# A change to a kernel

A Trainium2 kernel in raw Bass. Each change is traced through the code before it is run; then its result is given, and at the end why.

## The inputs

From the reference program:

~~~python
kernel_name = 'mk_dlrm_tower_d1_rec_r8_64a30c'
~~~

The reference program's inputs, by name, type and shape:

~~~text
r_dense_features: float32 [2048, 128]
ids: int32 [2048, 26]
tbl_0: float32 [1000, 128]
tbl_1: float32 [1250, 128]
tbl_2: float32 [1000, 128]
tbl_3: float32 [125000, 128]
tbl_4: float32 [1250, 128]
tbl_5: float32 [12500, 128]
tbl_6: float32 [1000, 128]
tbl_7: float32 [1000, 128]
tbl_8: float32 [12500, 128]
tbl_9: float32 [12500, 128]
tbl_10: float32 [1250, 128]
tbl_11: float32 [1250, 128]
tbl_12: float32 [1000, 128]
tbl_13: float32 [1000, 128]
tbl_14: float32 [12500, 128]
tbl_15: float32 [1250, 128]
tbl_16: float32 [12500, 128]
tbl_17: float32 [12500, 128]
tbl_18: float32 [1000, 128]
tbl_19: float32 [12500, 128]
tbl_20: float32 [1000, 128]
tbl_21: float32 [12500, 128]
tbl_22: float32 [1000, 128]
tbl_23: float32 [1000, 128]
tbl_24: float32 [1000, 128]
tbl_25: float32 [1000, 128]
W_top1: float32 [607, 512]
b_top1: float32 [512]
W_top2: float32 [512, 256]
b_top2: float32 [256]
W_top3: float32 [256, 1]
~~~

## The kernel

This version passes the check below.

~~~python
from contextlib import ExitStack
import numpy as np
import concourse.bass as bass
import concourse.mybir as mybir
ALU = mybir.AluOpType
ACT = mybir.ActivationFunctionType
F32 = mybir.dt.float32
F32R = mybir.dt.float32r
I32 = mybir.dt.int32
P = 128
TABLES = 26
FIELDS = TABLES + 1
COLS = FIELDS - 1
PAIRS = FIELDS * (FIELDS - 1) // 2
CHUNKS = 3
PC = PAIRS // CHUNKS
TILES = 16
UNITS = TILES // 2
UNIT = 2 * P
QUAD = 4
GROUPS = P // QUAD
BATCH = 8
BATCHES = GROUPS // BATCH
PAIR = 2
HALF = P // 2
USED = HALF + PAIR * FIELDS
CHOICE = [25, 24, 23, 22, 20, 18, 13, 12, 7]
PER_UNIT = [9] * 8
NS = len(CHOICE)
SELECTED_ROWS = 1000
CELLS = 8
PADDED_ROWS = P * CELLS
TABLE_OF = [None] + [t for t in range(TABLES) if t not in CHOICE] + CHOICE[::-1]
def gathered(T):
    return TABLES - PER_UNIT[T // 2]
def lots(T):
    return [list(range(f, min(f + 4, gathered(T) + 1))) for f in range(1, gathered(T) + 1, 4)]
FIRST_ROW = [sum(gathered(t) for t in range(T)) for T in range(TILES + 1)]
FIRST_LOT = [sum(len(lots(t)) for t in range(T)) for T in range(TILES + 1)]
LOT_OF_ROW = [FIRST_LOT[T] + n for T in range(TILES) for n, lot in enumerate(lots(T)) for f in lot]
NL = max(len(lots(T)) for T in range(TILES))
FIRST_SPREAD = [sum(PER_UNIT[:u]) for u in range(UNITS + 1)]
SPLIT_FIRST = [1, 3, 5, 7]
SPLIT_ORDER = SPLIT_FIRST + [k for k in range(NS) if k not in SPLIT_FIRST]
GRAM_ROOMS = 3
SLOTS = 8
LOT_AT = {4: [0, 2, 4, 6], 5: [0, 2, 3, 5, 6], 6: [0, 1, 3, 4, 6, 7]}
PART = 4
TABLE_PARTS = CELLS // PART
WINDOW = 2 * SLOTS - 1
ROWS_RING = 40
ET_RING = 4
IDS_RING = 4
PARTS_RING = 3
X_RING = 4
L1, L2 = 4, 2
PIECES = L1 + L2 + 1
SHARED_FROM = 13
def cells_before(u, w):
    return min(PER_UNIT[u] * CELLS, PER_UNIT[u] * CELLS * w // WINDOW)
def parts_by(u, w):
    return min(PER_UNIT[u] * TABLE_PARTS, cells_before(u, w) // PART + PARTS_RING)
def window_of(s, m):
    return (s + 1) // 2, m + SLOTS * ((s + 1) % 2)
def lots_at(s, m):
    return [n for n, at in enumerate(LOT_AT[len(lots(s))]) if at == m] if s < TILES else []
def batches_at(m):
    return {0: (0, 1), 2: (2, 3)}.get(m, ())
PIECE_AT = {}
for _T in range(TILES - 3):
    for _p in range(PIECES):
        PIECE_AT.setdefault((_T + 2, _p + 1), []).append((_T, _p))
for _p, _m in enumerate([1, 1, 2, 2, 3, 3, 4]):
    PIECE_AT.setdefault((TILES - 1, _m), []).append((TILES - 3, _p))
for _p in range(PIECES):
    PIECE_AT.setdefault((TILES, SLOTS - 1), []).append((TILES - 2, _p))
def run_width(f):
    return COLS if f == 0 else COLS // 2
def pair_loads():
    loads, at = [], 0
    for f in range(FIELDS - 1):
        width, c, row = run_width(f), at // PC, at % PC
        assert row + width <= PC
        if loads and loads[-1][2:4] == [width, c]:
            loads[-1][1] += 1
        else:
            loads.append([f, 1, width, c, row])
        at += width
    assert at == PAIRS
    return loads
LOADS = pair_loads()
def pair_order():
    field = [0] + [1 + t for t in TABLE_OF[1:]]
    order = []
    for f in range(FIELDS - 1):
        for cell in range(f * FIELDS, f * FIELDS + run_width(f)):
            a, b = sorted((field[cell // COLS], field[cell % COLS + 1]))
            order.append(a * (2 * FIELDS - a - 1) // 2 + b - a - 1)
    return order
def reference_order():
    assert sorted(pair_order()) == list(range(PAIRS))
    return pair_order()
def dlrm_tower(nc, xT_in, ids_rows, ids_cols, tables, W_top1, b_top1, W_top2, b_top2, W_top3, out):
    N1, N2 = W_top1.shape[1], W_top2.shape[1]
    assert N1 == L1 * P and N2 == L2 * P and W_top1.shape[0] == 2 * P + PAIRS
    assert all(tables[t].shape[0] == PADDED_ROWS for t in CHOICE)
    out_v = out.rearrange("(p t) o -> p (t o)", p=P)
    gram_dram = nc.dram_tensor("gram_dram", [TILES, FIELDS * COLS, P], F32, kind="Internal").ap()
    with ExitStack() as ctx:
        def sb(name, shape, dt=F32):
            return ctx.enter_context(nc.sbuf_tensor(name, shape, dt))
        def pb(name, shape):
            return ctx.enter_context(nc.psum_tensor(name, shape, F32))
        def sem(name):
            return ctx.enter_context(nc.semaphore(name))
        ids = sb("ids", [P, TILES, TABLES], I32)
        ids_spread = sb("ids_spread", [P, IDS_RING, UNIT], I32)
        row_int = sb("row_int", [P, CELLS], I32)
        row_of = sb("row_of", [P, CELLS])
        ident = sb("ident", [P, P])
        table_hi = sb("table_hi", [P, NS, CELLS, P], F32R)
        table_lo = sb("table_lo", [P, NS, CELLS, P], F32R)
        rows = sb("rows", [P, ROWS_RING, P])
        onehot = sb("onehot", [P, PARTS_RING, PART, UNIT], F32R)
        eT = sb("eT", [P, ET_RING, GROUPS, QUAD, FIELDS])
        gram = sb("gram", [P, 2, PAIR, COLS, GROUPS])
        xT = sb("xT", [P, X_RING, UNIT])
        pairs = sb("pairs", [P, 2, CHUNKS, UNIT])
        w1d = sb("w1d", [P, N1])
        w1p = sb("w1p", [P, CHUNKS, N1])
        w2 = sb("w2", [P, L1, N2])
        w3 = sb("w3", [P, L2])
        b1 = sb("b1", [P, L1])
        b2 = sb("b2", [P, L2])
        h1T = sb("h1T", [P, L1, UNIT])
        h2T = sb("h2T", [P, L2, UNIT])
        y_all = sb("y_all", [P, TILES])
        rooms = [flat[:, k * CELLS * P:(k + 1) * CELLS * P] for flat, count in (
                     (gram[:, :, :, :, :].rearrange("p b i g q -> p (b i g q)"), GRAM_ROOMS),
                     (eT[:, 2:4, :, :, :].rearrange("p t q i f -> p (t q i f)"), 6)) for k in range(count)]
        raws = [rooms[SPLIT_ORDER.index(k)] for k in range(NS)]
        w1x = h1T[:, :, :].rearrange("p c s -> p (c s)").rearrange("p (h n) -> p h n", h=2)
        turned = [pb(f"turned{i}", [P, 4, P]) for i in range(2)]
        product = [pb(f"product{i}", [P, 512]) for i in range(2)]
        layer_ps = [pb(f"layer_ps{i}", [P, 512]) for i in range(2)]
        chosen_ps = [pb(f"chosen_ps{i}", [P, 512]) for i in range(2)]
        ids_in = sem("ids_in")
        spread_in = [sem(f"spread_in{i}") for i in range(IDS_RING)]
        raw_in = [sem(f"raw_in{k}") for k in range(NS)]
        x_in = [sem(f"x_in{i}") for i in range(X_RING)]
        w_in = sem("w_in")
        ident_clear = sem("ident_clear")
        ident_ready = sem("ident_ready")
        row_int_ready = sem("row_int_ready")
        row_of_ready = sem("row_of_ready")
        table_hi_ready = sem("table_hi_ready")
        table_lo_ready = sem("table_lo_ready")
        w1d_ready = sem("w1d_ready")
        landed = [[sem(f"landed{i}_{n}") for n in range(NL)] for i in range(3)]
        lots_turned = sem("lots_turned")
        lots_out = sem("lots_out")
        parts_made = sem("parts_made")
        parts_used = sem("parts_used")
        chosen_out = sem("chosen_out")
        dense_filled = sem("dense_filled")
        products_ready = sem("products_ready")
        products_out = [sem("products_out_dve"), sem("products_out_act")]
        gram_stored = [sem(f"gram_stored{i}") for i in range(2)]
        pairs_in = [sem(f"pairs_in{i}") for i in range(4)]
        layer_ready = sem("layer_ready")
        layer_out = sem("layer_out")
        out_done = sem("out_done")
        WEIGHTS = 7
        def copier(T, m):
            return 0 if T >= SHARED_FROM and m % 2 else 1
        def copied(who, T, m):
            last = T * BATCHES + m
            return sum(copier(n // BATCHES, n % BATCHES) == who for n in range(last + 1))
        def stored(T):
            return 16 * QUAD * (T // 2 + 1)
        block = ctx.enter_context(nc.Block())
        @block.sync
        def _(sp):
            def load_spread(u, k):
                i = FIRST_SPREAD[u] + k
                if i >= IDS_RING:
                    sp.wait_ge(parts_made, TABLE_PARTS * (i - IDS_RING + 1))
                sp.dma_start(ids_spread[:, i % IDS_RING, :],
                             ids_rows[k:k + 1, u * UNIT:(u + 1) * UNIT].partition_broadcast(P))\
                  .then_inc(spread_in[i % IDS_RING], 16)
            def load_table(k):
                sp.dma_start(raws[k], tables[CHOICE[k]].rearrange("(p c) d -> p (c d)", p=P))\
                  .then_inc(raw_in[k], 16)
            def load_x(u):
                if u >= X_RING:
                    sp.wait_ge(layer_ready, PIECES * (2 * (u - X_RING) + 1) + L1)
                sp.dma_start(xT[:, u % X_RING, :], xT_in[:, u * UNIT:(u + 1) * UNIT])\
                  .then_inc(x_in[u % X_RING], 16)
            def store(T):
                for who in range(2):
                    if copied(who, T, BATCHES - 1):
                        sp.wait_ge(products_out[who], copied(who, T, BATCHES - 1))
                cells = gram_dram[T].rearrange("(f g) (i q) -> i f g q", g=COLS, i=QUAD)
                for i in range(QUAD if T < TILES - 1 else QUAD // 2):
                    at = HALF * (i // PAIR) + FIELDS * (i % PAIR)
                    sp.dma_start(cells[i], gram[at:at + FIELDS, T % 2, i % PAIR, :, :])\
                      .then_inc(gram_stored[T % 2], 16)
            def bring_back(T):
                u = T // 2
                if T >= 4:
                    sp.wait_ge(layer_ready, PIECES * (T - 4) + L1)
                sp.wait_ge(gram_stored[T % 2], stored(T))
                for f0, fields, width, c, row in LOADS if T < TILES - 1 else LOADS[0::2]:
                    sp.dma_start(pairs[row:row + fields * width, u % 2, c, (T % 2) * P:(T % 2 + 1) * P],
                                 gram_dram[T][f0 * FIELDS:f0 * FIELDS + max(width, fields * FIELDS), :]
                                 .rearrange("(f w) s -> f w s", f=fields)[:, 0:width])\
                      .then_inc(pairs_in[T % 4], 16)
            sp.dma_start(ids[:, :, :], ids_cols).then_inc(ids_in, 16)
            load_spread(0, 0)
            load_table(0)
            load_spread(0, 1)
            load_table(1)
            load_spread(0, 2)
            load_spread(0, 3)
            load_table(2)
            load_x(0)
            for k in range(3, NS):
                load_table(k)
                if k + 1 < PER_UNIT[0]:
                    load_spread(0, k + 1)
            load_x(1)
            for k in range(3):
                load_spread(1, k)
            sp.dma_start(w1x[:, 0, :], W_top1[0:P, :]).then_inc(w_in, 16)
            sp.dma_start(w1x[:, 1, :], W_top1[P + PAIRS:2 * P + PAIRS, :]).then_inc(w_in, 16)
            sp.dma_start(w1p[0:PC, :, :], W_top1[P:P + PAIRS, :].rearrange("(c p) n -> p c n", p=PC))\
              .then_inc(w_in, 16)
            sp.dma_start(w2[:, :, :], W_top2.rearrange("(c p) n -> p c n", p=P)).then_inc(w_in, 16)
            sp.dma_start(w3[:, :], W_top3.rearrange("(c p) o -> p (c o)", p=P),
                         allow_slow_non_contiguous=True).then_inc(w_in, 16)
            sp.dma_start(b1[:, :], b_top1.rearrange("(c p) -> p c", p=P),
                         allow_slow_non_contiguous=True).then_inc(w_in, 16)
            sp.dma_start(b2[:, :], b_top2.rearrange("(c p) -> p c", p=P),
                         allow_slow_non_contiguous=True).then_inc(w_in, 16)
            load_x(2)
            load_x(3)
            for s in range(1, TILES + 1):
                if s % 2 == 1 and X_RING <= (s + 3) // 2 < UNITS:
                    load_x((s + 3) // 2)
                u, half = (s + 1) // 2, s % 2 == 0
                ahead = [] if u >= UNITS else [(u, k) for k in range(3, PER_UNIT[u])] if not half else \
                    [(u + 1, k) for k in range(3)] if u + 1 < UNITS else []
                cut = 2 if half else 3
                for u, k in ahead[:cut]:
                    load_spread(u, k)
                store(s - 1)
                if not half:
                    for u, k in ahead[cut:-1]:
                        load_spread(u, k)
                bring_back(s - 1)
                for u, k in ahead[cut:] if half else ahead[cut:][-1:]:
                    load_spread(u, k)
            sp.wait_ge(layer_out, PIECES * TILES)
            sp.dma_start(out_v, y_all[:, :]).then_inc(out_done, 16)
            sp.wait_ge(out_done, 16)
        @block.gpsimd
        def _(pool):
            nc.gpsimd.iota(row_int[:, :], pattern=[[1, CELLS]], base=0, channel_multiplier=CELLS)\
              .then_inc(row_int_ready, 1)
            nc.gpsimd.memset(ident[:, :], 0.0).then_inc(ident_clear, 1)
            pool.wait_ge(ident_clear, 1)
            nc.gpsimd.affine_select(out=ident[:, :], in_=ident[:, :], compare_op=ALU.not_equal, fill=1.0,
                                    base=0, pattern=[[-1, P]], channel_multiplier=1).then_inc(ident_ready, 1)
            pool.wait_ge(ids_in, 16)
            for T in range(TILES):
                for n, lot in enumerate(lots(T)):
                    for f in lot:
                        at = FIRST_ROW[T] + f - 1
                        if at >= ROWS_RING:
                            pool.wait_ge(lots_turned, LOT_OF_ROW[at - ROWS_RING] + 1)
                        nc.gpsimd.indirect_dma_start(
                            out=rows[:, at % ROWS_RING, :], out_offset=None, in_=tables[TABLE_OF[f]],
                            in_offset=bass.IndirectOffsetOnAxis(
                                ap=ids[:, T, TABLE_OF[f]:TABLE_OF[f] + 1], axis=0),
                        ).then_inc(landed[T % 3][n], 16)
        @block.vector
        def _(dve):
            dve.wait_ge(row_int_ready, 1)
            nc.vector.tensor_copy(row_of[:, :], row_int[:, :]).then_inc(row_of_ready, 1)
            dve.wait_ge(row_of_ready, 1)
            def make_part(u, h):
                i, at = FIRST_SPREAD[u] + h // TABLE_PARTS, FIRST_SPREAD[u] * TABLE_PARTS + h
                if h % TABLE_PARTS == 0:
                    dve.wait_ge(spread_in[i % IDS_RING], 16 * (i // IDS_RING + 1))
                if at >= PARTS_RING:
                    dve.wait_ge(parts_used, at - PARTS_RING + 1)
                for j in range(PART):
                    c = PART * (h % TABLE_PARTS) + j
                    made = nc.vector.tensor_scalar(onehot[:, at % PARTS_RING, j, :], ids_spread[:, i % IDS_RING, :],
                                                   row_of[:, c:c + 1], None, ALU.is_equal)
                made.then_inc(parts_made, 1)
            def lower_part(k):
                dve.wait_ge(table_hi_ready, SPLIT_ORDER.index(k) + 1)
                nc.vector.tensor_tensor(table_lo[:, k, :, :].rearrange("p c d -> p (c d)"),
                                        raws[k][:, :],
                                        table_hi[:, k, :, :].rearrange("p c d -> p (c d)").bitcast(F32),
                                        ALU.subtract).then_inc(table_lo_ready, 1)
            def copy_products(T, m):
                at = T * BATCHES + m
                if m < 2 and T >= 2:
                    dve.wait_ge(gram_stored[T % 2], stored(T - 2))
                dve.wait_ge(products_ready, at + 1)
                nc.vector.tensor_copy(
                    gram[0:USED, T % 2, :, :, m * BATCH:(m + 1) * BATCH].rearrange("p i g k -> p k (i g)"),
                    product[m % 2][0:USED, 0:BATCH * PAIR * COLS].rearrange("p (k c) -> p k c", k=BATCH))\
                  .then_inc(products_out[0], 1)
            def layer(job, p):
                first = job % 2 * P
                bank = layer_ps[(PIECES * job + p) % 2]
                if job == 0 and p == 0:
                    dve.wait_ge(w1d_ready, 1)
                dve.wait_ge(layer_ready, PIECES * job + p + 1)
                if p < L1:
                    nc.vector.tensor_scalar(h1T[:, p, first:first + P], bank[:, 0:P], b1[:, p:p + 1], 0.0,
                                            ALU.add, ALU.max).then_inc(layer_out, 1)
                elif p < L1 + L2:
                    nc.vector.tensor_scalar(h2T[:, p - L1, first:first + P], bank[:, 0:P], b2[:, p - L1:p - L1 + 1],
                                            0.0, ALU.add, ALU.max).then_inc(layer_out, 1)
                else:
                    nc.vector.tensor_copy(y_all[:, job:job + 1], bank[:, 0:1]).then_inc(layer_out, 1)
            for k in range(NS):
                make_part(0, 2 * k)
                if k in SPLIT_FIRST:
                    lower_part(k)
                make_part(0, 2 * k + 1)
            for n, k in enumerate(SPLIT_ORDER[len(SPLIT_FIRST):]):
                lower_part(k)
                if n < PARTS_RING:
                    make_part(1, n)
            for s in range(1, TILES + 1):
                if s == 2:
                    dve.wait_ge(w_in, 16 * WEIGHTS)
                    nc.vector.tensor_tensor(w1d[:, :], w1x[:, 0, :], w1x[:, 1, :], ALU.add).then_inc(w1d_ready, 1)
                for m in range(SLOTS):
                    for n in batches_at(m):
                        if copier(s - 1, n) == 0:
                            copy_products(s - 1, n)
                    u, w = window_of(s, m)
                    if u < UNITS and 0 < w < WINDOW:
                        for h in range(parts_by(u, w - 1), parts_by(u, w)):
                            make_part(u, h)
                    if u + 1 < UNITS and w == WINDOW:
                        for h in range(PARTS_RING):
                            make_part(u + 1, h)
                    for job, p in PIECE_AT.get((s, m), []):
                        layer(job, p)
            for p in range(PIECES):
                layer(TILES - 1, p)
        @block.scalar
        def _(act):
            def upper_part(k):
                act.wait_ge(raw_in[k], 16)
                nc.scalar.copy(table_hi[:, k, :, :].rearrange("p c d -> p (c d)"), raws[k][:, :])\
                  .then_inc(table_hi_ready, 1)
            def free(T):
                if T >= ET_RING:
                    act.wait_ge(products_ready, BATCHES * (T - ET_RING + 1))
            def copy_lot(T, n):
                L, f0, k = FIRST_LOT[T] + n, lots(T)[n][0], len(lots(T)[n])
                if n == 0:
                    free(T)
                act.wait_ge(lots_turned, L + 1)
                nc.scalar.copy(eT[:, T % ET_RING, :, :, f0:f0 + k].rearrange("p q i f -> p i q f"),
                               turned[L % 2][:, 0:k, :].rearrange("p f (i q) -> p i q f", i=QUAD))\
                  .then_inc(lots_out, 1)
            def copy_chosen(u, k):
                i, t = FIRST_SPREAD[u] + k, 2 * u % ET_RING
                if k == 0:
                    free(2 * u + 1)
                    if u == 1:
                        act.wait_ge(table_lo_ready, NS)
                act.wait_ge(parts_used, TABLE_PARTS * (i + 1))
                nc.scalar.copy(eT[:, t:t + 2, :, :, FIELDS - 1 - k].rearrange("p t q i -> p t i q"),
                               chosen_ps[i % 2][:, 0:UNIT].rearrange("p (t i q) -> p t i q", t=2, i=QUAD))\
                  .then_inc(chosen_out, 1)
            def copy_dense(u):
                t = 2 * u % ET_RING
                act.wait_ge(x_in[u % X_RING], 16 * (u // X_RING + 1))
                free(2 * u + 1)
                nc.scalar.copy(eT[:, t:t + 2, :, :, 0].rearrange("p t q i -> p t i q"),
                               xT[:, u % X_RING, :].rearrange("p (t i q) -> p t i q", t=2, i=QUAD))\
                  .then_inc(dense_filled, 1)
            def copy_products(T, m):
                at = T * BATCHES + m
                if T == 0 and m == 0:
                    act.wait_ge(table_lo_ready, GRAM_ROOMS)
                if m < 2 and T >= 2:
                    act.wait_ge(gram_stored[T % 2], stored(T - 2))
                act.wait_ge(products_ready, at + 1)
                nc.scalar.copy(
                    gram[0:USED, T % 2, :, :, m * BATCH:(m + 1) * BATCH].rearrange("p i g k -> p k (i g)"),
                    product[m % 2][0:USED, 0:BATCH * PAIR * COLS].rearrange("p (k c) -> p k c", k=BATCH))\
                  .then_inc(products_out[1], 1)
            def finish_products():
                T = TILES - 1
                act.wait_ge(products_out[0], copied(0, T, BATCHES - 1))
                act.wait_ge(products_out[1], copied(1, T, BATCHES - 1))
                cells = gram_dram[T].rearrange("(f g) (i q) -> i f g q", g=COLS, i=QUAD)
                for i in range(QUAD // 2, QUAD):
                    at = HALF * (i // PAIR) + FIELDS * (i % PAIR)
                    act.dma_start(cells[i], gram[at:at + FIELDS, T % 2, i % PAIR, :, :])\
                       .then_inc(gram_stored[T % 2], 16)
                act.wait_ge(layer_ready, PIECES * (T - 4) + L1)
                act.wait_ge(gram_stored[T % 2], stored(T))
                for f0, fields, width, c, row in LOADS[1::2]:
                    act.dma_start(pairs[row:row + fields * width, T // 2 % 2, c, T % 2 * P:(T % 2 + 1) * P],
                                  gram_dram[T][f0 * FIELDS:f0 * FIELDS + max(width, fields * FIELDS), :]
                                  .rearrange("(f w) s -> f w s", f=fields)[:, 0:width])\
                       .then_inc(pairs_in[T % 4], 16)
            upper_part(1)
            for k in range(NS):
                copy_chosen(0, k)
                if k in EARLY_LOTS:
                    copy_lot(0, EARLY_LOTS[k])
                for n in {0: [3], 2: [5], 4: [7], 6: [0], 7: [2], 8: [4, 6, 8]}.get(k, []):
                    upper_part(n)
            copy_dense(0)
            for s in range(1, TILES + 1):
                for m in range(SLOTS):
                    for n in batches_at(m):
                        if copier(s - 1, n) == 1:
                            copy_products(s - 1, n)
                    for n in lots_at(s, m):
                        copy_lot(s, n)
                    u, w = window_of(s, m)
                    if u < UNITS and w < WINDOW:
                        for k in range(cells_before(u, w) // CELLS, cells_before(u, w + 1) // CELLS):
                            copy_chosen(u, k)
                    if s % 2 == 1 and m == 1 and u < UNITS:
                        copy_dense(u)
            finish_products()
        @block.tensor
        def _(pe):
            def select(u, cells):
                for q in cells:
                    k, c = divmod(q, CELLS)
                    i = FIRST_SPREAD[u] + k
                    at = FIRST_SPREAD[u] * TABLE_PARTS + q // PART
                    whole = u == 0 and k not in SPLIT_FIRST
                    if c == 0:
                        if whole:
                            pe.wait_ge(raw_in[k], 16)
                        elif u <= 1:
                            pe.wait_ge(table_hi_ready, SPLIT_ORDER.index(k) + 1)
                            pe.wait_ge(table_lo_ready, SPLIT_ORDER.index(k) + 1)
                        if i >= 2:
                            pe.wait_ge(chosen_out, i - 1)
                    if q % PART == 0:
                        pe.wait_ge(parts_made, at + 1)
                    hot = onehot[:, at % PARTS_RING, q % PART, :]
                    if whole:
                        last = nc.tensor.matmul(chosen_ps[i % 2][:, 0:UNIT], raws[k][:, c * P:(c + 1) * P],
                                                hot.bitcast(F32), start=(c == 0), stop=(c == CELLS - 1))
                    else:
                        nc.tensor.matmul(chosen_ps[i % 2][:, 0:UNIT], table_hi[:, k, c, :], hot,
                                         start=(c == 0), stop=False)
                        last = nc.tensor.matmul(chosen_ps[i % 2][:, 0:UNIT], table_lo[:, k, c, :], hot,
                                                start=False, stop=(c == CELLS - 1))
                    if q % PART == PART - 1:
                        last.then_inc(parts_used, 1)
            def transpose_lot(T, n):
                L, lot = FIRST_LOT[T] + n, lots(T)[n]
                pe.wait_ge(landed[T % 3][n], 16 * sum(len(lots(t)[n]) for t in range(T % 3, T + 1, 3) if n < len(lots(t))))
                if L >= 2:
                    pe.wait_ge(lots_out, L - 1)
                for k, f in enumerate(lot):
                    last = nc.tensor.transpose(turned[L % 2][:, k, :], rows[:, (FIRST_ROW[T] + f - 1) % ROWS_RING, :],
                                               ident[:, :])
                last.then_inc(lots_turned, 1)
            def multiply(T, m):
                at = T * BATCHES + m
                if m == 0:
                    pe.wait_ge(lots_out, FIRST_LOT[T + 1])
                    pe.wait_ge(chosen_out, FIRST_SPREAD[T // 2 + 1])
                    pe.wait_ge(dense_filled, T // 2 + 1)
                if at >= 2:
                    who = copier((at - 2) // BATCHES, (at - 2) % BATCHES)
                    pe.wait_ge(products_out[who], copied(who, (at - 2) // BATCHES, (at - 2) % BATCHES))
                for k in range(BATCH):
                    q = m * BATCH + k
                    for half in range(QUAD // PAIR):
                        first = half * PAIR
                        last = nc.tensor.matmul(product[m % 2][half * HALF:half * HALF + PAIR * FIELDS,
                                                               k * PAIR * COLS:(k + 1) * PAIR * COLS],
                                                eT[:, T % ET_RING, q, first:first + PAIR, :].rearrange("p i f -> p (i f)"),
                                                eT[:, T % ET_RING, q, first:first + PAIR, 1:FIELDS],
                                                start=True, stop=True, tile_position=(0, half * HALF))
                last.then_inc(products_ready, 1)
            def layer(job, p):
                u, first = job // 2, job % 2 * P
                j = PIECES * job + p
                bank = layer_ps[j % 2]
                if j >= 2:
                    pe.wait_ge(layer_out, j - 1)
                if p < L1:
                    if j == 0:
                        pe.wait_ge(w_in, 16 * WEIGHTS)
                        pe.wait_ge(w1d_ready, 1)
                    nc.tensor.matmul(bank[:, 0:P], w1d[:, p * P:(p + 1) * P],
                                     xT[:, u % X_RING, first:first + P], start=True, stop=False)
                    if p == 0:
                        pe.wait_ge(pairs_in[job % 4], 16 * len(LOADS) * (job // 4 + 1))
                    for c in range(CHUNKS):
                        last = nc.tensor.matmul(bank[:, 0:P], w1p[0:PC, c, p * P:(p + 1) * P],
                                                pairs[0:PC, u % 2, c, first:first + P],
                                                start=False, stop=(c == CHUNKS - 1))
                elif p < L1 + L2:
                    pe.wait_ge(layer_out, PIECES * job + L1)
                    for c in range(L1):
                        last = nc.tensor.matmul(bank[:, 0:P], w2[:, c, (p - L1) * P:(p - L1 + 1) * P],
                                                h1T[:, c, first:first + P], start=(c == 0), stop=(c == L1 - 1))
                else:
                    pe.wait_ge(layer_out, PIECES * job + L1 + L2)
                    for c in range(L2):
                        last = nc.tensor.matmul(bank[:, 0:1], h2T[:, c, first:first + P], w3[:, c:c + 1],
                                                start=(c == 0), stop=(c == L2 - 1))
                last.then_inc(layer_ready, 1)
            pe.wait_ge(ident_ready, 1)
            for bank in product:
                for k in range(4):
                    nc.tensor.transpose(bank[:, k * P:(k + 1) * P], ident[:, :], ident[:, :])
            for k in range(PER_UNIT[0]):
                select(0, range(k * CELLS, (k + 1) * CELLS))
                if k in EARLY_LOTS:
                    transpose_lot(0, EARLY_LOTS[k])
            for s in range(1, TILES + 1):
                for m in range(SLOTS):
                    for n in batches_at(m):
                        multiply(s - 1, n)
                    for n in lots_at(s, m):
                        transpose_lot(s, n)
                    u, w = window_of(s, m)
                    if u < UNITS and w < WINDOW:
                        select(u, range(cells_before(u, w), cells_before(u, w + 1)))
                    for job, p in PIECE_AT.get((s, m), []):
                        layer(job, p)
            for p in range(PIECES):
                layer(TILES - 1, p)
    return nc
EARLY_LOTS = {1: 0, 3: 1, 4: 2, 6: 3, 7: 4}
def kernel(**inputs):
    import concourse.bacc as bacc
    from concourse.bass_utils import run_bass_kernel_spmd
    nc = bacc.Bacc("TRN2", target_bir_lowering=False, num_devices=1)
    by_tile = lambda a: np.ascontiguousarray(
        a.reshape(P, TILES, a.shape[1]).transpose(2, 1, 0).reshape(a.shape[1], P * TILES))
    W = inputs["W_top1"]
    order = np.concatenate([np.arange(P), P + np.array(reference_order()), np.arange(P + PAIRS, W.shape[0])])
    ids = np.ascontiguousarray(inputs["ids"])
    named = {"xT": by_tile(np.asarray(inputs["r_dense_features"])), "ids_rows": by_tile(ids)[CHOICE],
             "ids_cols": ids.reshape(P, TILES, TABLES), "W_top1": np.ascontiguousarray(np.asarray(W)[order])}
    for name in [f"tbl_{t}" for t in range(TABLES)] + ["b_top1", "W_top2", "b_top2", "W_top3"]:
        named[name] = np.ascontiguousarray(inputs[name])
    for t in CHOICE:
        assert named[f"tbl_{t}"].shape[0] == SELECTED_ROWS
        named[f"tbl_{t}"] = np.pad(named[f"tbl_{t}"], ((0, PADDED_ROWS - SELECTED_ROWS), (0, 0)))
    arrays = {f"in_{name}": a for name, a in named.items()}
    aps = {name: nc.dram_tensor(f"in_{name}", a.shape, mybir.dt.from_np(a.dtype), kind="ExternalInput").ap()
           for name, a in named.items()}
    out = nc.dram_tensor("out_y", [ids.shape[0], 1], F32, kind="ExternalOutput").ap()
    dlrm_tower(nc, aps["xT"], aps["ids_rows"], aps["ids_cols"], [aps[f"tbl_{t}"] for t in range(TABLES)],
               aps["W_top1"], aps["b_top1"], aps["W_top2"], aps["b_top2"], aps["W_top3"], out)
    return run_bass_kernel_spmd(nc, [arrays], core_ids=[0]).results[0]["out_y"]
~~~

## The check

Each version is built for the chip and then run in the instruction-level simulator with its race detector on. The run must end, and the outputs must be finite and agree with the reference within bounds. A version can fail by a data race, a semaphore race, a deadlock, NaN or inf, wrong values, a read of memory that it has not written, or a refusal by the build. The simulator fills memory that was never written with NaN and refuses most reads of bytes that still belong to an earlier tile. The race detector takes semaphore waits and drains, with what follows from them, as order. Queue order serves between TensorE's matmuls and transposes, except in the row-tile case below; on another engine it does not order a compute instruction's write after an earlier compute instruction's read, whatever the distance. It also counts as data races, when nothing orders them, two engines on one PSUM bank and 32-partition quadrant, reads included; two matmuls from different row tiles of one tiling mode into one bank and quadrant; and two Pool instructions in which different Q7 cores both read or both write the same 16 partitions, the cores being counted from each operand's start partition. A wait on an engine's compute instruction covers its earlier compute instructions. Most reads of SBUF or PSUM bytes last written under another tensor's name are refused, padding included.

## Change 1, to the kernel above

~~~diff
--- before.py
+++ after.py
@@ -55,6 +55,8 @@
 X_RING = 4
 L1, L2 = 4, 2
 PIECES = L1 + L2 + 1
+OWN_FROM = TILES - 2
+WARM_TURNS = 4
 SHARED_FROM = 13
 def cells_before(u, w):
     return min(PER_UNIT[u] * CELLS, PER_UNIT[u] * CELLS * w // WINDOW)
@@ -171,6 +173,8 @@
         layer_out = sem("layer_out")
         out_done = sem("out_done")
         WEIGHTS = 7
+        def own_layer_ps(job, p):
+            return chosen_ps[job - OWN_FROM][:, p * P:(p + 1) * P]
         def copier(T, m):
             return 0 if T >= SHARED_FROM and m % 2 else 1
         def copied(who, T, m):
@@ -316,7 +320,7 @@
                   .then_inc(products_out[0], 1)
             def layer(job, p):
                 first = job % 2 * P
-                bank = layer_ps[(PIECES * job + p) % 2]
+                bank = own_layer_ps(job, p) if job >= OWN_FROM and p < L1 else layer_ps[(PIECES * job + p) % 2]
                 if job == 0 and p == 0:
                     dve.wait_ge(w1d_ready, 1)
                 dve.wait_ge(layer_ready, PIECES * job + p + 1)
@@ -496,24 +500,34 @@
                                                 eT[:, T % ET_RING, q, first:first + PAIR, 1:FIELDS],
                                                 start=True, stop=True, tile_position=(0, half * HALF))
                 last.then_inc(products_ready, 1)
+            def dense_part(bank, job, p):
+                nc.tensor.matmul(bank[:, 0:P], w1d[:, p * P:(p + 1) * P],
+                                 xT[:, job // 2 % X_RING, job % 2 * P:job % 2 * P + P],
+                                 start=(job < OWN_FROM or p == 0), stop=False)
+            def keep_warm(n):
+                for who in range(2):
+                    pe.wait_ge(products_out[who], copied(who, TILES - 1, BATCHES - 1))
+                for _ in range(n):
+                    nc.tensor.matmul(product[0][:, 0:N2], ident[:, :], w2[:, 0, :], start=True, stop=True)
             def layer(job, p):
                 u, first = job // 2, job % 2 * P
                 j = PIECES * job + p
-                bank = layer_ps[j % 2]
-                if j >= 2:
+                bank = own_layer_ps(job, p) if job >= OWN_FROM and p < L1 else layer_ps[j % 2]
+                if j >= 2 and (job < OWN_FROM or p >= L1):
                     pe.wait_ge(layer_out, j - 1)
                 if p < L1:
                     if j == 0:
                         pe.wait_ge(w_in, 16 * WEIGHTS)
                         pe.wait_ge(w1d_ready, 1)
-                    nc.tensor.matmul(bank[:, 0:P], w1d[:, p * P:(p + 1) * P],
-                                     xT[:, u % X_RING, first:first + P], start=True, stop=False)
+                    if job < OWN_FROM:
+                        dense_part(bank, job, p)
                     if p == 0:
                         pe.wait_ge(pairs_in[job % 4], 16 * len(LOADS) * (job // 4 + 1))
                     for c in range(CHUNKS):
                         last = nc.tensor.matmul(bank[:, 0:P], w1p[0:PC, c, p * P:(p + 1) * P],
                                                 pairs[0:PC, u % 2, c, first:first + P],
-                                                start=False, stop=(c == CHUNKS - 1))
+                                                start=False,
+                                                stop=(c == CHUNKS - 1 and (job < OWN_FROM or p == L1 - 1)))
                 elif p < L1 + L2:
                     pe.wait_ge(layer_out, PIECES * job + L1)
                     for c in range(L1):
@@ -544,6 +558,11 @@
                         select(u, range(cells_before(u, w), cells_before(u, w + 1)))
                     for job, p in PIECE_AT.get((s, m), []):
                         layer(job, p)
+                    if s == TILES - 1 and m == 4:
+                        for job in range(OWN_FROM, TILES):
+                            for p in range(L1):
+                                dense_part(own_layer_ps(job, p), job, p)
+            keep_warm(WARM_TURNS)
             for p in range(PIECES):
                 layer(TILES - 1, p)
     return nc
~~~

### Trace

1. Hunks in order.
- Hunk 1 adds `OWN_FROM` = 14 and `WARM_TURNS` = 4.
- Hunk 2 adds `own_layer_ps(job, p)`: columns p·128 to p·128+127 of `chosen_ps[0]` (job 14) or `chosen_ps[1]` (job 15).
- Hunk 3 makes VectorE's `layer` read that slice for jobs 14 and 15 when p < 4.
- Hunk 4 adds `dense_part` and `keep_warm` (the latter writes `product[0]`, reads `ident` and `w2`, and waits on `products_out`). It also moves the PE output of jobs 14 and 15, p < 4, drops the `layer_out` wait there, and changes the start and stop flags.
- Hunk 5 issues eight dense parts at s=15, m=4, and `keep_warm(4)` before job 15's pieces.

2. Are the banks free when the dense parts are issued? `chosen_ps` is written by `select`. `window_of(14, m)` gives u=7, w=m+8, and `w < WINDOW` ends at m=6. At s=15, u=8 = UNITS, so no further `select` runs. ScalarE reads those banks in `copy_chosen` and raises `chosen_out`. Before the dense parts, PE runs `multiply(14, 0)` at s=15, m=0, which executes `pe.wait_ge(chosen_out, FIRST_SPREAD[T // 2 + 1])`. With T=14 that is FIRST_SPREAD[8] = 72, the final value. Every ScalarE read of both banks is complete by then, which closes the handover.

3. Are the dense operands written? Jobs 14 and 15 read `xT` slot 7 % 4 = 3, with columns 0:128 and 128:256. The unit 7 load is awaited by ScalarE in `copy_dense(7)`, and PE waits `dense_filled` >= 8 in `multiply(14, 0)`. So the x data arrives before s=15, m=4. `w1d` was waited on by PE at job 0, p=0, at slot (2, 1). No later x load refills slot 3. Nothing is open here.

4. Do the accumulation flags keep four slices alive in one bank? For job 14, `start=(job < OWN_FROM or p == 0)` gives True, False, False, False. The Trainium skill's PSUM page says that a first matmul with the start flag clears the bits of the whole 2 KiB bank on the quadrants written, and that a later one without it overwrites where the bit is clear. So p=0 clears all 512 columns and writes 0:128. The parts p=1, 2 and 3 find clear bits and overwrite. Later pair matmuls use `start=False` and add to set bits. Four slices of 128 fp32 fill exactly 2048 bytes. Job 15 does the same in `chosen_ps[1]`. The sums are right.

5. Does the early dense work disturb the other pieces? At s=15 PIECE_AT holds job 12's last stage or job 13's pieces, up to m=4, and all of them use `layer_ps`. Those banks are distinct from `chosen_ps`, so there is no overlap.

6. Which waits stand between the slices of job 14? PIECE_AT[(16, 7)] holds (14, 0) to (14, 6). For p=0, `if j >= 2 and (job < OWN_FROM or p >= L1)` is false, so there is no `layer_out` wait. PE waits `pairs_in[2]`, issues three matmuls into `chosen_ps[0]` columns 0:128, and the last raises `layer_ready` to 7·14+1 = 99. Then p=1 follows: again no `layer_out` wait, and `if p == 0` skips the `pairs_in` wait. Three matmuls go into `chosen_ps[0]` columns 128:256, with `layer_ready` reaching 100. The parts p=2 and p=3 are issued the same way into 256:384 and 384:512.

7. What does VectorE do meanwhile? `layer(14, 0)` executes `dve.wait_ge(layer_ready, PIECES * job + p + 1)`, a wait for 99, and then `tensor_scalar` reads `bank[:, 0:P]`, which is `chosen_ps[0]` columns 0:128 on all 128 partitions. Is that read ordered against PE's p=1 matmuls into the same bank? VectorE's wait covers only the p=0 matmuls and what precedes them. PE's next wait on `layer_out` comes at p=4: `pe.wait_ge(layer_out, j - 1)` with j=102, that is 101, then 102. So the p=1, 2 and 3 writes are ordered neither before nor after VectorE's p=0 read.

8. Do disjoint columns save it? The check counts two engines on one PSUM bank and 32-partition quadrant as a race, and the skill's PSUM page states that a different address in the same bank and quadrant still collides. The write spans four quadrants (M=128) and the read spans the same four. In the version before, pieces alternated `layer_ps[j % 2]` and waited `layer_out` >= j-1, so a bank was written only after its read. Both guards have been removed for these slices. The same conflict repeats at p=1 against p=2 and 3, at p=2 against p=3, and in job 15 on `chosen_ps[1]`.

9. Remaining places. `keep_warm` waits both `products_out` semaphores at their final counts for T=15, m=3. Those copies run on VectorE and ScalarE at s=16, ahead of anything that needs PE's later work, so no cycle forms. Its write of `product[0][:, 0:256]` follows all readers of that bank. `w2` is [P, 2, 256], so `w2[:, 0, :]` is 256 wide, and its load was waited on at job 0. `ident` is F32 against F32, and N=256 fits a bank.

10. Is there any deadlock from the dropped wait? `layer_ready` still rises once per piece and `layer_out` once per VectorE piece. The p=4 waits of 101 and 102 are met by VectorE's four job 14 pieces. SP's final 7·16 = 112 is reached. The run can finish.

11. Reading a slice whose group has `stop` False (p=0 to 2) is a second point to weigh. The skill says that the last-matmul flag has no observable effect on hardware and that a synchronised read in mid-group is allowed. How the simulator treats it is not printed, so nothing rests on it.

12. Weighing: values, bits, handover and waits hold. The unordered PE write and VectorE read in one bank at job 14, pieces 0 and 1, is present on every schedule because no semaphore separates them. The forecast is a data race by PSUM bank conflict, first met on `chosen_ps[0]`.

Verdict before the run: it fails with a data race (chance of passing: 4 in 100).

### Result

The version failed with a data race.

~~~text
PsumBankConflict: PSUM bank conflict (core 0): DVE READ(chosen_ps0) and the earlier PE WRITE(chosen_ps0) both use PSUM bank 6, partitions 0-31, and nothing orders them: the earlier instruction is PE instruction #2792 and engine DVE is only synchronized with PE instructions through #2791.
Prior Instruction I-6483 :  PE Matmult out=[dt.float32@chosen_ps0_set+128:[[512, 128], [1, 128]]] in=[dt.float32@pairs_set+768:[[1536, 117], [1, 128]], dt.float32@w1p_set+128:[[1536, 117], [1, 128]]] start_tensor_calc=False stop_tensor_calc=False tile_size=(128, 128) tile_position=(0, 0) 
Current Instruction I-2479 : DVE TensorScalarPtr wait:S[layer_ready]>=99 out=[dt.float32@h1T_set:[[1024, 128], [1, 128]]] in=[dt.float32@chosen_ps0_set:[[512, 128], [1, 128]], dt.float32@b1_set:[[4, 128], [1, 1]], 0] op0=AluOpType.add reverse0=False op1=AluOpType.max reverse1=False apply_transpose=False is_tensor_scalar_addr=False is_scalar_tensor_tensor=False is_tensor_tensor_scan=False negate_second_output=False  update:S[layer_out]++1
~~~

## Trying a fix

Steps 6 to 8 found it: DVE's read of `chosen_ps0` after `layer_ready` >= 99 covers PE through #2791, while PE #2792 writes columns from 128 in bank 6. Waiting for `PIECES * job + L1` orders all four slices before any read and keeps the shared bank.

~~~diff
--- before.py
+++ after.py
@@ -324,5 +324,5 @@
                 if job == 0 and p == 0:
                     dve.wait_ge(w1d_ready, 1)
-                dve.wait_ge(layer_ready, PIECES * job + p + 1)
+                dve.wait_ge(layer_ready, PIECES * job + (L1 if job >= OWN_FROM and p < L1 else p + 1))
                 if p < L1:
                     nc.vector.tensor_scalar(h1T[:, p, first:first + P], bank[:, 0:P], b1[:, p:p + 1], 0.0,
~~~

VectorE now waits for 102 in job 14 and 109 in job 15 before its first slice read, and no later PE instruction writes that bank. PE issues pieces 0 to 3 without a `layer_out` wait, so these counts are reached and no cycle forms. The remaining risk is the simulator's handling of `stop` being False on the first three slices; the bank's last matmul carries it, and it now precedes every read. Chance of passing: 88 in 100.

The patched version passed the check.

The run confirms that the bank conflict is gone and that the values agree, with `stop` left False on the first three slices; the patched version was not run on a chip. The patch cures the fault at every slice of jobs 14 and 15. It gives up the overlap of VectorE's early slice reads with PE's later slices. The early dense parts and `keep_warm` stay, though no run tested either alone.

## Why change 1 failed

The deciding rule, from the check and the Trainium skill's PSUM page, is that two engines on one bank and quadrant need order, even at disjoint columns. Before the change, alternating `layer_ps` banks and PE's wait on `layer_out` protected these lines.

A chip would be harmed if the accesses overlap, which is likely since PE does not pause (not run): the page measured PSUM_COLLISION at disjoint columns and mostly wrong data for the reader.

The trace in hindsight. The forecast before the change was run was right, and by the real cause. Steps 6 to 8 decided it, and they hold.

Step 5 is false in one clause: "At s=15 PIECE_AT holds job 12's last stage or job 13's pieces". Job 12 sits at s=14, slots 1 to 7; s=15 holds only job 13. The conclusion there stands, since job 13 uses `layer_ps`. Step 9 is false in one clause: "`w2` is [P, 2, 256]". The kernel declares it `[P, L1, N2]`, which is [P, 4, 256]; `w2[:, 0, :]` is still 256 wide, so that conclusion stands too.

The further conflicts named in step 8, among the later slices and in job 15, follow from the code but were not reported, because the run stopped at the first one. The patched version orders them too. Its values agree with the reference, which bears out step 4's bit arithmetic in the simulator. Step 11's mid-group read is left untested, because in the patched version each read comes after the matmul that carries the stop flag.

To carry over. When a change packs several matmul outputs into one PSUM bank and drops the waits between them, check whether another engine reads one slice while TensorE writes the next; within one 32-partition quadrant, disjoint columns give no protection.
